# A change to a kernel

A Trainium2 kernel in raw Bass. Each change is traced through the code before it is run; then its result is given, and at the end why.

## The inputs

The reference program's inputs, by name, type and shape:

~~~text
x: float32 [128, 128, 256]
adj: int32 [128, 128, 128]
L0_gnn_W_fc: float32 [32, 256]
L0_gnn_W_attn: float32 [1, 64]
L1_gnn_attn_w: float32 [3, 512]
L1_gnn_attn_b: float32 [3]
L1_gnn_W1: float32 [3, 256, 1024]
L1_gnn_b1: float32 [3, 1024]
L1_gnn_W2: float32 [3, 1024, 256]
L1_gnn_b2: float32 [3, 256]
L1_gnn_g1: float32 [3, 256]
L1_gnn_beta1: float32 [3, 256]
L1_gnn_g2: float32 [3, 256]
L1_gnn_beta2: float32 [3, 256]
~~~

## The kernel

This version passes the check below. Parts that the changes do not touch are left out, as marked.

~~~python
from contextlib import ExitStack
import concourse.bass as bass
from concourse import mybir
ALU = mybir.AluOpType
ACT = mybir.ActivationFunctionType
AX = mybir.AxisListType.X
F32 = mybir.dt.float32
F32R = mybir.dt.float32r
BF16 = mybir.dt.bfloat16
I32 = mybir.dt.int32
P = 128
T = 4
# ... lines 13 to 18 left out
    def nth(self, unit, per=1, j=None):
        return unit * per + (per if j is None else j) + self.off * per
    def nth0(self, group, per=1, j=None):
        return group * per + (per if j is None else j) + self.off0 * per
def build(nc, x, adj, w_fc, w_attn0, attn_w, attn_b, w1, b1, w2, b2, g1, beta1, g2, beta2, out):
    B, N, D = x.shape
    L = w1.shape[0]
    F = w1.shape[2]
    O = w_fc.shape[0]
    K1 = D // P
    C = F // P
# ... lines 30 to 35 stand in the diff
        return n % PER // CH
    def group(n):
        return n // PER * CH + n % CH
    x_u = x.rearrange("(g t) n d -> g n t d", t=T)
    adj_u = adj.rearrange("(g t) n m -> g n t m", t=T)
    out_u = out.rearrange("(g t) n d -> g n t d", t=T)
    xs_u = nc.dram_tensor("x_scratch", (L * G, P, T, D), F32, kind="Internal").ap()
    r_u = nc.dram_tensor("r_scratch", (G, P, T, D), F32, kind="Internal").ap()
    m_u = nc.dram_tensor("m_scratch", (G, P, T, P // 2), I32, kind="Internal").ap()
    ctx = ExitStack()
    with ctx:
        def sb(name, shape, dt=F32):
            return ctx.enter_context(nc.sbuf_tensor(name, shape, dt))
        def sem(name):
            return ctx.enter_context(nc.semaphore(name))
# ... lines 51 to 57 left out
        g2_row = sb("g2_row", [P, L, D])
        beta2_row = sb("beta2_row", [P, L, D])
        aw_row = sb("aw_row", [P, L, 2 * D])
        ab_col = sb("ab_col", [P, L])
# ... lines 62 to 65 left out
        v_row = sb("v_row", [P, 2, D])
        ident = sb("ident", [P, P])
        ident_b = sb("ident_b", [P, P], BF16)
# ... lines 69 to 71 left out
        xb = [sb(f"xb{i}", [P, T, D]) for i in range(2)]
# ... lines 73 to 75 left out
        g_hi = sb("g_hi", [P, C, T * P], F32R)
        g_lo = sb("g_lo", [P, C, T * P], F32R)
        e1 = sb("e1", [P, T, P])
        e2 = sb("e2", [P, T, P])
        et = sb("et", [P, T, P])
        wfc = et[0:O, :, :].rearrange("p t m -> p (t m)")[:, 0:D]
        ub = sb("ub", [P, T, D])
# ... lines 83 to 92 stand in the diff
        rinv = sb("rinv", [P, T])
        st1 = sb("st1", [P, T, 6])
        mv1 = sb("mv1", [P, T, 2])
        ve1 = sb("ve1", [P, T])
        rs1 = sb("rs1", [P, T])
        st2 = sb("st2", [P, T, 6])
        mv2 = sb("mv2", [P, T, 2])
        ve2 = sb("ve2", [P, T])
        rs2 = sb("rs2", [P, T])
        xin = [sb(f"xin{i}", [P, T, D]) for i in range(2)]
        h0 = [sb(f"h0_{i}", [P, T, D]) for i in range(2)]
        elu_e = vb
        elu_r = sb("elu_r", [P, T, D])
        et0 = sb("et0", [P, T, P])
        m0 = sb("m0", [P, T, P], BF16)
        dots0 = sb("dots0", [P, 2, T])
        small0 = sb("small0", [P, 5, T])
        cc0 = sb("cc0", [P, 2, T])
# ... lines 111 to 113 left out
        mv3 = sb("mv3", [P, T, 2])
        ve3 = sb("ve3", [P, T])
        rs3 = sb("rs3", [P, T])
        nm3 = sb("nm3", [P, T])
        st4 = sb("st4", [P, T, 6])
        mv4 = sb("mv4", [P, T, 2])
        ve4 = sb("ve4", [P, T])
        rs4 = sb("rs4", [P, T])
        nm4 = sb("nm4", [P, T])
# ... lines 123 to 131 stand in the diff
        zeroed = sem("zeroed")
        ident_ready = sem("ident_ready")
# ... lines 134 to 139 left out
        adj_in = sem("adj_in")
        x_in = sem("x_in")
        y_out = sem("y_out")
        r_in = sem("r_in")
        m_in = sem("m_in")
# ... lines 145 to 150 stand in the diff
        dots_ready = sem("dots_ready")
        scores_ready = sem("scores_ready")
        max_steps = sem("max_steps")
        cc_ready = sem("cc_ready")
        e12_ready = sem("e12_ready")
        e_ready = sem("e_ready")
        rinv_ready = sem("rinv_ready")
        et_ps = sem("et_ps")
        et_ready = sem("et_ready")
        agg_done = sem("agg_done")
        u_done = sem("u_done")
        st1_ready = sem("st1_ready")
        mv1_ready = sem("mv1_ready")
        ve1_ready = sem("ve1_ready")
        rs1_ready = sem("rs1_ready")
        z_ready = sem("z_ready")
        h_scaled = sem("h_scaled")
        h_ready = sem("h_ready")
        zt_ps = sem("zt_ps")
        zt_hi_ready = sem("zt_hi_ready")
        zt_lo_ready = sem("zt_lo_ready")
        ff1_done = sem("ff1_done")
# ... lines 173 to 178 stand in the diff
        mv2_ready = sem("mv2_ready")
        ve2_ready = sem("ve2_ready")
        rs2_ready = sem("rs2_ready")
        z2_ready = sem("z2_ready")
        xo_scaled = sem("xo_scaled")
        xo_shifted = sem("xo_shifted")
        xo_ready = sem("xo_ready")
        masks0_ready = sem("masks0_ready")
        dots0_ready = sem("dots0_ready")
        scores0_ready = sem("scores0_ready")
        max0_steps = sem("max0_steps")
        cc0_ready = sem("cc0_ready")
        e12_0_ready = sem("e12_0_ready")
        e0_ready = sem("e0_ready")
        rinv0_ready = sem("rinv0_ready")
        et0_ps = sem("et0_ps")
        et0_ready = sem("et0_ready")
        agg0_done = sem("agg0_done")
        elu_parts = sem("elu_parts")
        elu_sum = sem("elu_sum")
        x1_ready = sem("x1_ready")
        st3_ready = sem("st3_ready")
        mv3_ready = sem("mv3_ready")
        ve3_ready = sem("ve3_ready")
        rs3_ready = sem("rs3_ready")
        nm3_ready = sem("nm3_ready")
        x_made = sem("x_made")
        st4_ready = sem("st4_ready")
        mv4_ready = sem("mv4_ready")
        ve4_ready = sem("ve4_ready")
        rs4_ready = sem("rs4_ready")
        nm4_ready = sem("nm4_ready")
        h0_ready = sem("h0_ready")
# ... lines 212 to 221 stand in the diff
        def middle(s):
# ... lines 223 to 245 stand in the diff
        def _(sp):
            def spread(v):
# ... lines 248 to 272 left out
                    sp.dma_start(raw2[l % 2][k][:, :, :], w2[l].rearrange("(c p) d -> p c d", p=P)[
                        :, k * HC:(k + 1) * HC, :]).then_inc(w_in[l], 16)
# ... lines 275 to 285 stand in the diff
                    sp.dma_start(m1[(s + 3) % 2][:, :, :].bitcast(I32), pick(m_u, st, group(s + 3))).then_inc(m_in, 16)
                    if layer(s + 3) == 0 and (group(s + 3) < CH or group(s + 3) == G - 1):
                        sp.wait_ge(h_out, 16 * st.nth0(group(s + 3)))
                    if live(s + 1):
# ... lines 290 to 323 stand in the diff
            sp.wait_ge(h_out, 16 * G)
            sp.wait_ge(m_out, 16 * G)
        @block.tensor
        def _(pe):
# ... lines 328 to 332 left out
            for l in range(L):
                pe.wait_ge(w_in[l], 16 * 2 * K1)
                for c in range(C):
                    for k in range(K1):
                        mm = pe.matmul(ps_u[0][:, l * C + c:l * C + c + 1],
                                       raw1[l % 2][k].rearrange("p t d -> p (t d)")[:, c * P:(c + 1) * P],
                                       beta1_col[:, l, k:k + 1], start=(k == 0), stop=(k == K1 - 1))
                mm.then_inc(b1_ps, 1)
            pe.wait_ge(b1_ready, 1)
# ... lines 342 to 356 stand in the diff
                    pe.matmul(ps_u[t // 2][:, t % 2 * D:(t % 2 + 1) * D], weights[:, t, :], rows[:, t, :],
# ... lines 358 to 363 stand in the diff
                        return
# ... lines 365 to 398 stand in the diff
                    if late(s - 1) is not None:
                        pe.wait_ge(elu_parts, st.nth0(late(s - 1)))
                    if live(s):
                        pe.wait_ge(zt_lo_ready, st.nth(s))
                    aggregate(et, xb[(s + 1) % 2], agg_done)
                hidden(1)
# ... lines 405 to 417 stand in the diff
                    pe.wait_ge(z_ready, st.nth(s + 1))
                    for k in range(K1):
                        for t in range(T):
# ... lines 421 to 448 stand in the diff
            for l in range(L):
                act.wait_ge(const_in, 16 * 12)
                act.wait_ge(w_in[l], 16 * 2 * K1)
                for k in range(K1):
                    act.activation(w1_hi[:, l, k, :], raw1[l % 2][k].rearrange("p t d -> p (t d)"), ACT.Copy,
                                   scale=g1_col[:, l, k:k + 1]).then_inc(w_hi_ready, 1)
                    act.activation(w2_hi[:, l, k * HC:(k + 1) * HC, :], raw2[l % 2][k][:, :, :],
# ... lines 456 to 464 stand in the diff
            def norm_relu(dst, src, rs, nm):
                for t in range(T):
                    a = act.activation(dst[:, t, :], src[:, t, :], ACT.Relu, bias=nm[:, t:t + 1], scale=rs[:, t:t + 1])
# ... lines 468 to 486 stand in the diff
                        a = act.activation(zt_hi[:, k, :], ps_u[k][:, :], ACT.Copy)
# ... lines 488 to 501 stand in the diff
                        src = ps_u[t // 2][:, t % 2 * D:(t % 2 + 1) * D]
                        act.activation(elu_e[:, t, :], src, ACT.Exp, scale=rinv0[:, t:t + 1])
                        a = act.activation(elu_r[:, t, :], src, ACT.Relu, scale=rinv0[:, t:t + 1])
                    a.then_inc(elu_parts, 1)
                if live(s + 2):
                    act.wait_ge(et_ps, st.nth(s + 2))
# ... lines 508 to 526 stand in the diff
            done = [0]
            def link(ins):
                done[0] += 1
                ins.then_inc(pro, 1)
                dve.wait_ge(pro, done[0])
# ... lines 532 to 536 left out
            for l in range(L):
                dve.wait_ge(w_in[l], 16 * 2 * K1)
                for k in range(K1):
                    dve.wait_ge(w_hi_ready, 2 * (K1 * l + k) + 1)
                    dve.scalar_tensor_tensor(out=w1_lo[:, l, k, :], in0=raw1[l % 2][k].rearrange("p t d -> p (t d)"),
                                             scalar=g1_col[:, l, k:k + 1], in1=w1_hi[:, l, k, :].bitcast(F32),
                                             op0=ALU.mult, op1=ALU.subtract).then_inc(w_ready, 1)
                    dve.wait_ge(w_hi_ready, 2 * (K1 * l + k) + 2)
                    dve.tensor_tensor(w2_lo[:, l, k * HC:(k + 1) * HC, :], raw2[l % 2][k][:, :, :],
                                      w2_hi[:, l, k * HC:(k + 1) * HC, :].bitcast(F32),
                                      ALU.subtract).then_inc(w_ready, 1)
# ... lines 548 to 555 stand in the diff
                    dve.tensor_scalar(sm[:, 1, :], dot[:, 0, :], per_head, None, ALU.add).then_inc(steps_sem, 1)
                dve.wait_ge(steps_sem, nth(u, 3, 1))
                dve.tensor_tensor(sm[:, 2, :], sm[:, 0, :], sm[:, 1, :], ALU.add).then_inc(steps_sem, 1)
                dve.wait_ge(steps_sem, nth(u, 3, 2))
                dve.scalar_tensor_tensor(out=sm[:, 3, :], in0=sm[:, 2, :], scalar=SLOPE, in1=sm[:, 2, :],
                                         op0=ALU.mult, op1=ALU.max).then_inc(steps_sem, 1)
                dve.wait_ge(steps_sem, nth(u, 3, 3))
                dve.tensor_tensor(cols[:, 0, :], sm[:, 1, :], sm[:, 3, :], ALU.subtract)
                dve.scalar_tensor_tensor(out=cols[:, 1, :], in0=sm[:, 1, :], scalar=SLOPE, in1=sm[:, 3, :],
                                         op0=ALU.mult, op1=ALU.subtract).then_inc(ready, 1)
# ... lines 566 to 573 left out
            def row_dots(nth, u, dot, rows, vec, ready):
                for t in range(T):
                    for j in range(2):
                        if t:
                            dve.wait_ge(ready, nth(u, 2 * T, 2 * t + j - 1))
                        dve.tensor_tensor_reduce(junk[:, j, :], rows[:, t, :], vec(j), 1.0, 0.0,
                                                 ALU.mult, ALU.add, dot[:, j, t:t + 1]).then_inc(ready, 1)
            def statistics(rows, st_t, ready):
                for t in range(T):
                    ins = dve.bn_stats(st_t[:, t, :], rows[:, t, :])
                ins.then_inc(ready, 1)
            def variance(nth, u, st_t, mv, ve, mv_ready, ve_ready):
                for t in range(T):
                    ins = dve.bn_aggr(mv[:, t, :], st_t[:, t, :])
# ... lines 588 to 644 stand in the diff
                    dve.wait_ge(scores_ready, st.nth(s + 2))
# ... lines 646 to 670 stand in the diff
                                             in0=elu_e.rearrange("p t d -> p (t d)"), scalar=1.0,
# ... lines 672 to 718 stand in the diff
            pool.memset(ident[:, :], 0.0).then_inc(zeroed, 1)
            pool.memset(ident_b[:, :], 0.0).then_inc(zeroed, 1)
            pool.wait_ge(zeroed, 2)
            for m in (ident, ident_b):
# ... lines 723 to 728 left out
            def all_graphs(row):
                return row.unsqueeze(1).to_broadcast((P, T, D))
            def take_waits():
                pool.tensor_tensor(spare[:, :], neg_half[:, 0:1], neg_half[:, 0:1], ALU.mult)
            def inverse_root(value, ve, rs, ve_ready, rs_ready):
                pool.wait_ge(ve_ready, value)
                pool.tensor_tensor(rs[:, :], ve[:, :], neg_half[:, :], ALU.pow).then_inc(rs_ready, 1)
# ... lines 736 to 760 stand in the diff
                    if live(s - 1):
                        pool.wait_ge(v_done, st.nth(s - 1, 2))
                    h = hb[(s + 1) % 2]
# ... lines 764 to 771 stand in the diff
                    if v0:
                        pool.wait_ge(scores0_ready, st.nth0(v0 - 1))
                    take_waits()
                    pool.tensor_scalar(m0[:, :, :], adj_i[:, :, :], 0.0, -BIG,
                                       ALU.is_equal, ALU.mult).then_inc(masks0_ready, 1)
                    pool.wait_ge(masks0_ready, st.nth0(v0))
                    pool.tensor_tensor(adj_i[:, :, :], adj_i[:, :, :], eye_i[:, :].unsqueeze(1).to_broadcast((P, T, P)),
                                       ALU.add).then_inc(masks_sum, 1)
                    pool.wait_ge(masks_sum, st.nth0(v0))
                    if v0:
                        pool.wait_ge(m_out, 16 * st.nth0(v0 - 1))
# ... lines 783 to 788 stand in the diff
def kernel(**inputs):
# ... lines 790 to 803 left out
~~~

## The check

Each version is built for the chip and then run in the instruction-level simulator with its race detector on. The run must end, and the outputs must be finite and agree with the reference within bounds. A version can fail by a data race, a semaphore race, a deadlock, NaN or inf, wrong values, a read of memory that it has not written, or a refusal by the build. The simulator fills memory that was never written with NaN and refuses most reads of bytes that still belong to an earlier tile.

## Change 1, to the kernel above

~~~diff
--- before.py
+++ after.py
@@ -30,6 +30,7 @@
     G = B // T
     CH = 8
     PER = L * CH
+    FILL = 7
     U = L * G
     assert N == P and K1 == 2 and C == 8 and L == 3 and G % CH == 0
     def layer(n):
@@ -83,10 +84,11 @@
         vb = sb("vb", [P, T, D])
         xo = sb("xo", [P, T, D])
         adj_i = sb("adj_i", [P, T, P], I32)
+        g_full = adj_i.rearrange("p t m -> p (t m)").bitcast(F32)
         m1 = [sb(f"m1_{i}", [P, T, P], BF16) for i in range(2)]
         m_new = sb("m_new", [P, T, P], BF16)
         dots = [sb(f"dots_{i}", [P, 2, T]) for i in range(2)]
-        junk = e2.rearrange("p t m -> p (t m)").rearrange("p (j d) -> p j d", j=2)
+        junk = ub
         small = sb("small", [P, 5, T])
         cc = sb("cc", [P, 2, T])
         rsum = sb("rsum", [P, T])
@@ -123,9 +125,11 @@
         HC = C // 2
         raw1 = [xb, [ub, vb]]
         raw2 = [hb, [xo, elu_r]]
-        bank = [ctx.enter_context(nc.psum_tensor(f"bank{i}", [P, 512], F32)) for i in range(5)]
-        ps_y = bank[3:5]
+        bank = [ctx.enter_context(nc.psum_tensor(f"bank{i}", [P, 512], F32)) for i in range(4)]
+        ps_y = bank[2:4]
+        turn = [0, 1, 2, 3, 0, 2, 1, 3]
         ps_s = ctx.enter_context(nc.psum_tensor("ps_s", [P, T * P], F32))
+        ps_s0 = ctx.enter_context(nc.psum_tensor("ps_s0", [P, T * P], F32))
         ps_u = [ctx.enter_context(nc.psum_tensor(f"ps_u{i}", [P, 512], F32)) for i in range(2)]
         const_in = sem("const_in")
         w_in = [sem(f"w_in{l}") for l in range(L)]
@@ -145,6 +149,7 @@
         m_out = sem("m_out")
         h_out = sem("h_out")
         xin_in = sem("xin_in")
+        xr_in = sem("xr_in")
         r_out = sem("r_out")
         masks_sum = sem("masks_sum")
         masks_ready = sem("masks_ready")
@@ -173,6 +178,7 @@
         g_hi_ready = sem("g_hi_ready")
         gelu_done = sem("gelu_done")
         g_lo_ready = sem("g_lo_ready")
+        g_lo_pool = sem("g_lo_pool")
         ff2_done = sem("ff2_done")
         v_done = sem("v_done")
         st2_ready = sem("st2_ready")
@@ -212,10 +218,10 @@
         def live(u):
             return 0 <= u < U
         def early_step(v):
-            return v - 6 if v < CH else 2 + L * (v - CH)
-        stage_of = {early_step(v) + j: {} for v in range(G) for j in range(3)}
+            return v - FILL if v < CH else 2 + L * (v - CH)
+        stage_of = {early_step(v) + j: {} for v in range(G) for j in range(4)}
         for v in range(G):
-            for j in range(3):
+            for j in range(4):
                 stage_of[early_step(v) + j][j] = v
         def early(s):
             return stage_of.get(s, {}).get(0)
@@ -223,23 +229,31 @@
             return stage_of.get(s, {}).get(1)
         def late(s):
             return stage_of.get(s, {}).get(2)
-        def slot(v):
-            return v % 2 if v < CH else 0
-        def before(v):
-            return next((w for w in range(v - 1, -1, -1) if slot(w) == slot(v)), None)
+        def end(s):
+            return stage_of.get(s, {}).get(3)
+        def residual_x(v):
+            return xin[1] if v < CH else xin[0]
+        def made(v):
+            return xin[1] if v < CH else h0[v % 2]
+        POOL_LOW = (2, 5)
+        def low_done(eng, st, s, c):
+            own = [b for b in range(c + 1) if b in POOL_LOW]
+            eng.wait_ge(g_lo_ready, st.nth(s, C - len(POOL_LOW), c + 1 - len(own)))
+            if own:
+                eng.wait_ge(g_lo_pool, st.nth(s, len(POOL_LOW), len(own)))
         def pick(units, st, u):
             if isinstance(st.off, int):
                 return units[u]
             return units[bass.ds(st.off0 + u, 1)].rearrange("o n t d -> (o n) t d")
         def steps(eng, body):
-            for s in range(-6, PER):
+            for s in range(-FILL, PER):
                 body(Step(s))
             n = G // CH - 2
             with eng.Fori(0, n) as i:
                 i = nc.s_assert_within(i, 0, n - 1, skip_runtime_bounds_check_because="the loop ends before n")
                 for s in range(PER, 2 * PER):
                     body(Step(s, i * PER, i * CH))
-            for s in range(U - PER, U + 1):
+            for s in range(U - PER, U + 2):
                 body(Step(s))
         block = ctx.enter_context(nc.Block())
         @block.sync
@@ -275,11 +289,13 @@
             sp.wait_ge(w_hi_ready, 2 * K1 * L)
             def body(st):
                 s = st.s
-                v = early(s)
-                if v is not None:
-                    if v:
-                        sp.wait_ge(masks_ready, st.nth0(v - 1))
-                    sp.dma_start(adj_i[:, :, :], pick(adj_u, st, v)).then_inc(adj_in, 16)
+                v0, v2, v3 = early(s), late(s), end(s)
+                if v0 is not None:
+                    if v0 > CH:
+                        sp.wait_ge(x1_ready, st.nth0(v0 - 1))
+                    elif v0:
+                        sp.wait_ge(h0_ready, st.nth0(v0 - 1))
+                    sp.dma_start(xin[0][:, :, :], pick(x_u, st, v0)).then_inc(xin_in, 16)
                 if live(s + 3):
                     if live(s + 2):
                         sp.wait_ge(scores_ready, st.nth(s + 2))
@@ -290,34 +306,36 @@
                         sp.wait_ge(u_done, st.nth(s + 1))
                     sp.dma_start(xb[(s + 3) % 2][:, :, :],
                                  pick(xs_u, st, layer(s + 3) * G + group(s + 3))).then_inc(x_in, 16)
-                if live(s - 1):
-                    sp.wait_ge(xo_ready, st.nth(s - 1))
-                    l, g = layer(s - 1), group(s - 1)
+                if live(s - 2):
+                    if s >= PER and live(s + 4) and layer(s + 4) == 0 and group(s + 4) % CH == CH - 1:
+                        sp.wait_ge(h_out, 16 * st.nth0(group(s + 4)))
+                    sp.wait_ge(xo_ready, st.nth(s - 2))
+                    l, g = layer(s - 2), group(s - 2)
                     dst = pick(out_u, st, g) if l == L - 1 else pick(xs_u, st, (l + 1) * G + g)
                     sp.dma_start(dst, xo[:, :, :]).then_inc(y_out, 16)
-                if live(s) and layer(s) == L - 1:
-                    sp.dma_start(xin[1][:, :, :], pick(r_u, st, group(s))).then_inc(r_in, 16)
-                v = late(s)
-                if v is not None:
-                    sp.wait_ge(x1_ready, st.nth0(v))
-                    sp.dma_start(pick(r_u, st, v), elu_r[:, :, :]).then_inc(r_out, 16)
-                v = early(s)
-                if v is not None:
-                    if v and v <= CH:
-                        sp.wait_ge(st4_ready, st.nth0(v - 1))
-                    if before(v) is not None:
-                        sp.wait_ge(x1_ready, st.nth0(before(v)))
-                    sp.dma_start(xin[slot(v)][:, :, :], pick(x_u, st, v)).then_inc(xin_in, 16)
-                v = early(s)
-                if v is not None:
-                    sp.wait_ge(masks_ready, st.nth0(v))
-                    sp.dma_start(pick(m_u, st, v), m_new[:, :, :].bitcast(I32)).then_inc(m_out, 16)
-                v = late(s)
-                if v is not None:
-                    sp.wait_ge(r_out, 16 * st.nth0(v))
-                    sp.wait_ge(m_out, 16 * st.nth0(v))
-                    sp.wait_ge(x_made, st.nth0(v))
-                    sp.dma_start(pick(xs_u, st, v), h0[slot(v)][:, :, :]).then_inc(h_out, 16)
+                if live(s - 1) and layer(s - 1) == L - 1:
+                    sp.dma_start(xin[1][:, :, :], pick(r_u, st, group(s - 1))).then_inc(r_in, 16)
+                if v0 is not None:
+                    if live(s):
+                        sp.wait_ge(g_lo_pool, st.nth(s, 2))
+                    if v0:
+                        sp.wait_ge(masks_ready, st.nth0(v0 - 1))
+                    sp.dma_start(adj_i[:, :, :], pick(adj_u, st, v0)).then_inc(adj_in, 16)
+                if v3 is not None:
+                    sp.wait_ge(r_out, 16 * st.nth0(v3))
+                    sp.wait_ge(m_out, 16 * st.nth0(v3))
+                    sp.wait_ge(x_made, st.nth0(v3))
+                    sp.dma_start(pick(xs_u, st, v3), made(v3)[:, :, :]).then_inc(h_out, 16)
+                if v2 is not None and v2 < CH:
+                    if v2:
+                        sp.wait_ge(h_out, 16 * st.nth0(v2 - 1))
+                    sp.dma_start(xin[1][:, :, :], pick(x_u, st, v2)).then_inc(xr_in, 16)
+                if v0 is not None:
+                    sp.wait_ge(masks_ready, st.nth0(v0))
+                    sp.dma_start(pick(m_u, st, v0), m_new[:, :, :].bitcast(I32)).then_inc(m_out, 16)
+                if v2 is not None:
+                    sp.wait_ge(x1_ready, st.nth0(v2))
+                    sp.dma_start(pick(r_u, st, v2), elu_r[:, :, :]).then_inc(r_out, 16)
             steps(sp, body)
             sp.wait_ge(y_out, 16 * U)
             sp.wait_ge(r_out, 16 * G)
@@ -342,15 +360,20 @@
             pe.wait_ge(w_ready, 2 * K1 * L)
             pe.wait_ge(w_hi_ready, 2 * K1 * L)
             pe.wait_ge(ident_ready, 2)
-            def score_rows(mask, dot, done):
-                for t in range(T):
-                    pe.matmul(ps_s[:, t * P:(t + 1) * P], dot[:, 1, t:t + 1].to_broadcast((P, P)), ident[:, :],
+            def score_rows(scores, mask, dot, done):
+                for t in range(T):
+                    pe.matmul(scores[:, t * P:(t + 1) * P], dot[:, 1, t:t + 1].to_broadcast((P, P)), ident[:, :],
                               is_transpose=True, start=(t == 0), stop=True, skip_group_check=True)
-                pe.matmul(ps_s[:, :], ident_b[:, :], mask.rearrange("p t m -> p (t m)"),
+                pe.matmul(scores[:, :], ident_b[:, :], mask.rearrange("p t m -> p (t m)"),
                           start=False, stop=True, skip_group_check=True).then_inc(done, 1)
-            def turn_weights(done):
-                for t in range(T):
-                    mm = pe.transpose(ps_s[:, t * P:(t + 1) * P], e1[:, t, :], ident[:, :])
+            def bank_read(st, s, c):
+                if c in POOL_LOW:
+                    pe.wait_ge(gelu_done, st.nth(s, C, c + 1))
+                else:
+                    pe.wait_ge(g_lo_ready, st.nth(s, C - 2, c + 1 - sum(b < c for b in POOL_LOW)))
+            def turn_weights(dst, done):
+                for t in range(T):
+                    mm = pe.transpose(dst[:, t * P:(t + 1) * P], e1[:, t, :], ident[:, :])
                 mm.then_inc(done, 1)
             def aggregate(weights, rows, done):
                 for t in range(T):
@@ -358,6 +381,7 @@
                               start=True, stop=True).then_inc(done, 1)
             def body(st):
                 s = st.s
+                v1, v2 = middle(s), late(s)
                 l = layer(s)
                 def hidden(c):
                     if not live(s):
@@ -365,34 +389,33 @@
                     if c == 0:
                         pe.wait_ge(zt_hi_ready, st.nth(s))
                         pe.wait_ge(zt_lo_ready, st.nth(s))
-                    if c in (3, 4) and live(s - 1):
-                        pe.wait_ge(v_done, st.nth(s - 1, 2, c - 2))
-                    if c >= 5:
-                        pe.wait_ge(g_lo_ready, st.nth(s, C, c - 4))
+                    if bank[turn[c]] in ps_y and c < 4 and live(s - 1):
+                        pe.wait_ge(v_done, st.nth(s - 1, 2, turn[c] - 1))
+                    if c >= 4:
+                        bank_read(st, s, turn[:4].index(turn[c]))
                     n = 0
                     for k in range(K1):
                         for w, z in ((w1_hi, zt_hi), (w1_hi, zt_lo), (w1_lo, zt_hi)):
-                            mm = pe.matmul(bank[c % 5][:, :], w[:, l, k, c * P:(c + 1) * P], z[:, k, :],
+                            mm = pe.matmul(bank[turn[c]][:, :], w[:, l, k, c * P:(c + 1) * P], z[:, k, :],
                                            start=(n == 0), stop=(n == 3 * K1 - 1))
                             n += 1
                     mm.then_inc(ff1_done, 1)
                 def second(r):
                     if not live(s):
                         return
+                    if r in (0, 2):
+                        bank_read(st, s, 5 if r == 0 else 7)
                     for c in range(C):
                         if r == 0:
-                            pe.wait_ge(g_lo_ready, st.nth(s, C, max(c + 1, 4)))
-                        if r == 2 and c == 0:
-                            pe.wait_ge(g_lo_ready, st.nth(s, C))
+                            low_done(pe, st, s, c)
                         y = ps_y[r // 2][:, r % 2 * D:(r % 2 + 1) * D]
                         for n, (g, w) in enumerate(((g_hi, w2_hi), (g_hi, w2_lo), (g_lo, w2_hi))):
                             mm = pe.matmul(y, g[:, c, r * P:(r + 1) * P], w[:, l, c, :],
                                            start=(c == 0 and n == 0), stop=(c == C - 1 and n == 2))
                     mm.then_inc(ff2_done, 1)
-                v2 = late(s)
                 if v2 is not None:
                     pe.wait_ge(e0_ready, st.nth0(v2))
-                    turn_weights(et0_ps)
+                    turn_weights(ps_s0, et0_ps)
                 hidden(0)
                 if live(s + 1):
                     pe.wait_ge(et_ready, st.nth(s + 1))
@@ -405,13 +428,15 @@
                 if live(s + 2):
                     pe.wait_ge(dots_ready, st.nth(s + 2, 2 * T))
                     pe.wait_ge(m_in, 16 * st.nth(s + 2))
-                    if v2 is not None:
-                        pe.wait_ge(et0_ready, st.nth0(v2))
-                    elif middle(s - 1) is not None:
-                        pe.wait_ge(e12_0_ready, st.nth0(middle(s - 1)))
                     if live(s + 1):
                         pe.wait_ge(et_ready, st.nth(s + 1))
-                    score_rows(m1[s % 2][:, :, :], dots[s % 2], scores_ready)
+                    score_rows(ps_s, m1[s % 2][:, :, :], dots[s % 2], scores_ready)
+                if v1 is not None:
+                    pe.wait_ge(dots0_ready, st.nth0(v1, 2 * T))
+                    pe.wait_ge(masks0_ready, st.nth0(v1))
+                    if v1:
+                        pe.wait_ge(et0_ready, st.nth0(v1 - 1))
+                    score_rows(ps_s0, m0[:, :, :], dots0, scores0_ready)
                 for c in range(2, C):
                     hidden(c)
                 if live(s + 1):
@@ -421,28 +446,19 @@
                             mm = pe.transpose(ps_u[k][:, t * P:(t + 1) * P], ub[:, t, k * P:(k + 1) * P], ident[:, :])
                     mm.then_inc(zt_ps, 1)
                 second(0)
-                second(1)
                 if v2 is not None:
                     pe.wait_ge(et0_ready, st.nth0(v2))
                     if live(s + 1):
                         pe.wait_ge(zt_lo_ready, st.nth(s + 1))
                     elif late(s - 1) is not None:
                         pe.wait_ge(elu_parts, st.nth0(late(s - 1)))
-                    aggregate(et0, h0[slot(v2)], agg0_done)
+                    aggregate(et0, h0[v2 % 2], agg0_done)
+                second(1)
                 second(2)
                 if live(s + 2):
                     pe.wait_ge(e_ready, st.nth(s + 2))
-                    turn_weights(et_ps)
+                    turn_weights(ps_s, et_ps)
                 second(3)
-                v1 = middle(s)
-                if v1 is not None:
-                    pe.wait_ge(dots0_ready, st.nth0(v1, 2 * T))
-                    pe.wait_ge(masks0_ready, st.nth0(v1))
-                    if live(s + 2):
-                        pe.wait_ge(et_ready, st.nth(s + 2))
-                    elif v2 is not None:
-                        pe.wait_ge(et0_ready, st.nth0(v2))
-                    score_rows(m0[:, :, :], dots0, scores0_ready)
             steps(pe, body)
         @block.scalar
         def _(act):
@@ -456,9 +472,9 @@
                                    ACT.Copy).then_inc(w_hi_ready, 1)
             act.wait_ge(w_ready, 2 * K1 * L)
             act.wait_ge(b1_ready, 1)
-            def exps(cols):
-                for t in range(T):
-                    src = ps_s[:, t * P:(t + 1) * P]
+            def exps(scores, cols):
+                for t in range(T):
+                    src = scores[:, t * P:(t + 1) * P]
                     act.activation(e1[:, t, :], src, ACT.Exp, bias=cols[:, 0, t:t + 1])
                     a = act.activation(e2[:, t, :], src, ACT.Exp, bias=cols[:, 1, t:t + 1], scale=SLOPE)
                 return a
@@ -468,19 +484,28 @@
                 return a
             def body(st):
                 s = st.s
-                v0, v1, v2 = early(s), middle(s), late(s)
+                v0, v1, v2, v3 = early(s), middle(s), late(s), end(s)
                 if v2 is not None:
                     act.wait_ge(et0_ps, st.nth0(v2))
                     if v2:
                         act.wait_ge(agg0_done, st.nth0(v2 - 1, T))
-                    act.activation(et0.rearrange("p t m -> p (t m)"), ps_s[:, :], ACT.Copy).then_inc(et0_ready, 1)
+                    act.activation(et0.rearrange("p t m -> p (t m)"), ps_s0[:, :], ACT.Copy).then_inc(et0_ready, 1)
                 if live(s):
                     for c in range(C):
                         act.wait_ge(ff1_done, st.nth(s, C, c + 1))
+                        block_in = bank[turn[c]][:, :]
                         bias = b1_eff[:, layer(s), c:c + 1]
-                        act.activation(g_hi[:, c, :], bank[c % 5][:, :], ACT.Gelu, bias=bias).then_inc(g_hi_ready, 1)
-                        act.wait_ge(g_hi_ready, st.nth(s, C, c + 1))
-                        act.activation(bank[c % 5][:, :], bank[c % 5][:, :], ACT.Gelu, bias=bias).then_inc(gelu_done, 1)
+                        act.activation(g_hi[:, c, :], block_in, ACT.Gelu, bias=bias).then_inc(g_hi_ready, 1)
+                        if c not in POOL_LOW:
+                            act.wait_ge(g_hi_ready, st.nth(s, C, c + 1))
+                            full = block_in
+                        else:
+                            full = g_full
+                            if c == POOL_LOW[0] and early(s - 1) is not None:
+                                act.wait_ge(masks_ready, st.nth0(early(s - 1)))
+                            elif c == POOL_LOW[1]:
+                                act.wait_ge(g_lo_pool, st.nth(s, 2, 1))
+                        act.activation(full, block_in, ACT.Gelu, bias=bias).then_inc(gelu_done, 1)
                 if live(s + 1):
                     act.wait_ge(zt_ps, st.nth(s + 1))
                     for k in range(K1):
@@ -488,14 +513,24 @@
                     a.then_inc(zt_hi_ready, 1)
                 if live(s + 2):
                     act.wait_ge(cc_ready, st.nth(s + 2))
-                    exps(cc).then_inc(e12_ready, 1)
+                    exps(ps_s, cc).then_inc(e12_ready, 1)
+                if v3 is not None:
+                    act.wait_ge(nm3_ready, st.nth0(v3))
+                    norm_relu(made(v3), elu_r, rs3, nm3).then_inc(x_made, 1)
+                if v0 is not None:
+                    act.wait_ge(nm4_ready, st.nth0(v0))
+                    if v0 >= 2:
+                        act.wait_ge(agg0_done, st.nth0(v0 - 2, T))
+                    if v0 >= CH + 2:
+                        act.wait_ge(h_out, 16 * st.nth0(v0 - 2))
+                    norm_relu(h0[v0 % 2], xin[0], rs4, nm4).then_inc(h0_ready, 1)
                 if v2 is not None:
                     act.wait_ge(rinv0_ready, st.nth0(v2))
                     if v2:
                         act.wait_ge(r_out, 16 * st.nth0(v2 - 1))
                         act.wait_ge(x_made, st.nth0(v2 - 1))
                     if live(s - 1):
-                        act.wait_ge(xo_scaled, st.nth(s - 1))
+                        act.wait_ge(z2_ready, st.nth(s - 1))
                     for t in range(T):
                         if t % 2 == 0:
                             act.wait_ge(agg0_done, st.nth0(v2, T, t + 2))
@@ -508,19 +543,11 @@
                     if live(s + 1):
                         act.wait_ge(agg_done, st.nth(s + 1, T))
                     act.activation(et.rearrange("p t m -> p (t m)"), ps_s[:, :], ACT.Copy).then_inc(et_ready, 1)
-                if v2 is not None:
-                    act.wait_ge(nm3_ready, st.nth0(v2))
-                    norm_relu(h0[slot(v2)], elu_r, rs3, nm3).then_inc(x_made, 1)
                 if v1 is not None:
                     act.wait_ge(cc0_ready, st.nth0(v1))
                     if live(s + 2):
                         act.wait_ge(et_ps, st.nth(s + 2))
-                    exps(cc0).then_inc(e12_0_ready, 1)
-                if v0 is not None:
-                    act.wait_ge(nm4_ready, st.nth0(v0))
-                    if before(v0) is not None:
-                        act.wait_ge(h_out, 16 * st.nth0(before(v0)))
-                    norm_relu(h0[slot(v0)], xin[slot(v0)], rs4, nm4).then_inc(h0_ready, 1)
+                    exps(ps_s0, cc0).then_inc(e12_0_ready, 1)
             steps(act, body)
         @block.vector
         def _(dve):
@@ -548,8 +575,8 @@
             dve.wait_ge(b1_ps, L)
             dve.tensor_tensor(b1_eff.rearrange("p l c -> p (l c)"), ps_u[0][:, 0:L * C],
                               b1_col.rearrange("p l c -> p (l c)"), ALU.add).then_inc(b1_ready, 1)
-            def branch_biases(nth, u, sm, dot, cols, per_head, steps_sem, ready):
-                dve.tensor_reduce(sm[:, 0, :], ps_s.rearrange("p (t m) -> p t m", t=T), AX, ALU.max)
+            def branch_biases(nth, u, scores, sm, dot, cols, per_head, steps_sem, ready):
+                dve.tensor_reduce(sm[:, 0, :], scores.rearrange("p (t m) -> p t m", t=T), AX, ALU.max)
                 if per_head is None:
                     dve.tensor_copy(sm[:, 1, :], dot[:, 0, :]).then_inc(steps_sem, 1)
                 else:
@@ -588,57 +615,45 @@
                 ins.then_inc(mv_ready, 1)
                 dve.wait_ge(mv_ready, nth(u))
                 dve.tensor_scalar(ve[:, :], mv[:, :, 1], EPS, None, ALU.add).then_inc(ve_ready, 1)
-            def normalise(rows, mv, rs, ready):
-                for t in range(T):
-                    ins = dve.tensor_scalar(rows[:, t, :], rows[:, t, :], mv[:, t, 0:1], rs[:, t:t + 1],
+            def normalise(dst, rows, mv, rs, ready):
+                for t in range(T):
+                    ins = dve.tensor_scalar(dst[:, t, :], rows[:, t, :], mv[:, t, 0:1], rs[:, t:t + 1],
                                             ALU.subtract, ALU.mult)
                 ins.then_inc(ready, 1)
             def body(st):
                 s = st.s
-                v0, v1, v2 = early(s), middle(s), late(s)
+                v0, v1, v2, v3 = early(s), middle(s), late(s), end(s)
                 def g_low(c):
-                    if not live(s):
-                        return
-                    dve.wait_ge(gelu_done, st.nth(s, C, c + 1))
-                    dve.tensor_tensor(g_lo[:, c, :], bank[c % 5][:, :], g_hi[:, c, :].bitcast(F32),
-                                      ALU.subtract).then_inc(g_lo_ready, 1)
-                def residual(half):
-                    if live(s + 1):
-                        if half == 0 and live(s):
-                            dve.wait_ge(h_ready, st.nth(s))
-                            dve.wait_ge(zt_ps, st.nth(s))
-                        dve.wait_ge(agg_done, st.nth(s + 1, T, 2 * half + 2))
-                        for t in range(2 * half, 2 * half + 2):
-                            ins = dve.scalar_tensor_tensor(
-                                out=ub[:, t, :], in0=ps_u[t // 2][:, t % 2 * D:(t % 2 + 1) * D],
-                                scalar=rinv[:, t:t + 1], in1=xb[(s + 1) % 2][:, t, :], op0=ALU.mult, op1=ALU.add)
-                        if half:
-                            ins.then_inc(u_done, 1)
+                    if live(s) and c not in POOL_LOW:
+                        dve.wait_ge(gelu_done, st.nth(s, C, c + 1))
+                        dve.tensor_tensor(g_lo[:, c, :], bank[turn[c]][:, :], g_hi[:, c, :].bitcast(F32),
+                                          ALU.subtract).then_inc(g_lo_ready, 1)
                 if live(s - 1):
                     dve.wait_ge(h_ready, st.nth(s - 1))
-                    if live(s - 2):
-                        dve.wait_ge(xo_scaled, st.nth(s - 2))
-                    if late(s - 1) is not None:
-                        dve.wait_ge(x1_ready, st.nth0(late(s - 1)))
                     for r in range(2):
                         dve.wait_ge(ff2_done, st.nth(s - 1, T, 2 * r + 2))
                         dve.tensor_tensor(vb[:, 2 * r:2 * r + 2, :], ps_y[r].rearrange("p (t d) -> p t d", d=D),
                                           hb[(s - 1) % 2][:, 2 * r:2 * r + 2, :], ALU.add).then_inc(v_done, 1)
-                    dve.wait_ge(v_done, st.nth(s - 1, 2))
-                    statistics(vb, st2, st2_ready)
-                    dve.wait_ge(st2_ready, st.nth(s - 1))
                 g_low(0)
-                residual(0)
-                g_low(1)
-                residual(1)
-                if live(s - 1):
-                    variance(st.nth, s - 1, st2, mv2, ve2, mv2_ready, ve2_ready)
-                g_low(2)
                 if live(s + 1):
+                    if live(s):
+                        dve.wait_ge(h_ready, st.nth(s))
+                        dve.wait_ge(zt_ps, st.nth(s))
+                    if live(s + 2):
+                        dve.wait_ge(dots_ready, st.nth(s + 2, 2 * T))
+                    if early(s - 1) is not None:
+                        dve.wait_ge(dots0_ready, st.nth0(early(s - 1), 2 * T))
+                    for t in range(T):
+                        if t % 2 == 0:
+                            dve.wait_ge(agg_done, st.nth(s + 1, T, t + 2))
+                        ins = dve.scalar_tensor_tensor(
+                            out=ub[:, t, :], in0=ps_u[t // 2][:, t % 2 * D:(t % 2 + 1) * D],
+                            scalar=rinv[:, t:t + 1], in1=xb[(s + 1) % 2][:, t, :], op0=ALU.mult, op1=ALU.add)
+                    ins.then_inc(u_done, 1)
                     dve.wait_ge(u_done, st.nth(s + 1))
                     statistics(ub, st1, st1_ready)
                     dve.wait_ge(st1_ready, st.nth(s + 1))
-                g_low(3)
+                g_low(1)
                 if live(s + 1):
                     variance(st.nth, s + 1, st1, mv1, ve1, mv1_ready, ve1_ready)
                 if live(s + 2):
@@ -646,25 +661,58 @@
                     if live(s + 1):
                         dve.wait_ge(e12_ready, st.nth(s + 1))
                     l2 = layer(s + 2)
-                    branch_biases(st.nth, s + 2, small, dots[s % 2], cc, ab_col[:, l2:l2 + 1], max_steps, cc_ready)
+                    branch_biases(st.nth, s + 2, ps_s, small, dots[s % 2], cc, ab_col[:, l2:l2 + 1], max_steps, cc_ready)
+                g_low(3)
+                if live(s + 1):
+                    dve.wait_ge(rs1_ready, st.nth(s + 1))
+                    normalise(ub, ub, mv1, rs1, z_ready)
                 g_low(4)
                 if live(s - 1):
-                    dve.wait_ge(rs2_ready, st.nth(s - 1))
-                    normalise(vb, mv2, rs2, z2_ready)
-                g_low(5)
-                if live(s + 1):
-                    dve.wait_ge(rs1_ready, st.nth(s + 1))
-                    normalise(ub, mv1, rs1, z_ready)
+                    dve.wait_ge(v_done, st.nth(s - 1, 2))
+                    statistics(vb, st2, st2_ready)
+                    dve.wait_ge(st2_ready, st.nth(s - 1))
                 g_low(6)
+                if live(s - 1):
+                    variance(st.nth, s - 1, st2, mv2, ve2, mv2_ready, ve2_ready)
                 g_low(7)
+                if v3 is not None:
+                    dve.wait_ge(rs3_ready, st.nth0(v3))
+                    dve.scalar_tensor_tensor(out=nm3[:, :], in0=mv3[:, :, 0], scalar=-1.0, in1=rs3[:, :],
+                                             op0=ALU.mult, op1=ALU.mult).then_inc(nm3_ready, 1)
                 if live(s + 1):
                     dve.wait_ge(zt_hi_ready, st.nth(s + 1))
                     for k in range(K1):
                         ins = dve.tensor_tensor(zt_lo[:, k, :], ps_u[k][:, :], zt_hi[:, k, :].bitcast(F32),
                                                 ALU.subtract)
                     ins.then_inc(zt_lo_ready, 1)
+                if live(s - 1):
+                    dve.wait_ge(rs2_ready, st.nth(s - 1))
+                    if live(s - 2):
+                        dve.wait_ge(y_out, 16 * st.nth(s - 2))
+                    normalise(xo, vb, mv2, rs2, z2_ready)
+                if v0 is not None:
+                    dve.wait_ge(xin_in, 16 * st.nth0(v0))
+                    statistics(xin[0], st4, st4_ready)
+                    dve.wait_ge(st4_ready, st.nth0(v0))
                 if live(s + 2):
                     weights(st.nth, s + 2, rsum, rinv, e12_ready, e_ready, rinv_ready)
+                if v0 is not None:
+                    variance(st.nth0, v0, st4, mv4, ve4, mv4_ready, ve4_ready)
+                if v1 is not None:
+                    dve.wait_ge(scores0_ready, st.nth0(v1))
+                    branch_biases(st.nth0, v1, ps_s0, small0, dots0, cc0, None, max0_steps, cc0_ready)
+                if live(s + 3):
+                    dve.wait_ge(x_in, 16 * st.nth(s + 3))
+                    if live(s + 1):
+                        dve.wait_ge(h_scaled, st.nth(s + 1))
+                        dve.wait_ge(zt_ps, st.nth(s + 1))
+                    l3 = layer(s + 3)
+                    row_dots(st.nth, s + 3, dots[(s + 3) % 2], xb[(s + 3) % 2],
+                             lambda j: aw_row[:, l3, j * D:(j + 1) * D], dots_ready)
+                if v0 is not None:
+                    dve.wait_ge(rs4_ready, st.nth0(v0))
+                    dve.scalar_tensor_tensor(out=nm4[:, :], in0=mv4[:, :, 0], scalar=-1.0, in1=rs4[:, :],
+                                             op0=ALU.mult, op1=ALU.mult).then_inc(nm4_ready, 1)
                 if v2 is not None:
                     dve.wait_ge(elu_parts, st.nth0(v2))
                     dve.scalar_tensor_tensor(out=elu_e.rearrange("p t d -> p (t d)"),
@@ -672,47 +720,24 @@
                                              in1=elu_r.rearrange("p t d -> p (t d)"),
                                              op0=ALU.min, op1=ALU.add).then_inc(elu_sum, 1)
                     dve.wait_ge(elu_sum, st.nth0(v2))
+                    if v2 < CH:
+                        dve.wait_ge(xr_in, 16 * st.nth0(v2))
                     dve.scalar_tensor_tensor(out=elu_r.rearrange("p t d -> p (t d)"),
                                              in0=elu_e.rearrange("p t d -> p (t d)"), scalar=-1.0,
-                                             in1=xin[slot(v2)].rearrange("p t d -> p (t d)"),
+                                             in1=residual_x(v2).rearrange("p t d -> p (t d)"),
                                              op0=ALU.add, op1=ALU.add).then_inc(x1_ready, 1)
                     dve.wait_ge(x1_ready, st.nth0(v2))
                     statistics(elu_r, st3, st3_ready)
-                if v0 is not None:
-                    dve.wait_ge(xin_in, 16 * st.nth0(v0))
-                    if v2 is not None:
-                        dve.wait_ge(st3_ready, st.nth0(v2))
-                    statistics(xin[slot(v0)], st4, st4_ready)
-                    dve.wait_ge(st4_ready, st.nth0(v0))
-                elif v2 is not None:
                     dve.wait_ge(st3_ready, st.nth0(v2))
-                if live(s + 3):
-                    dve.wait_ge(x_in, 16 * st.nth(s + 3))
-                    l3 = layer(s + 3)
-                    row_dots(st.nth, s + 3, dots[(s + 3) % 2], xb[(s + 3) % 2],
-                             lambda j: aw_row[:, l3, j * D:(j + 1) * D], dots_ready)
-                elif v0 is not None or v2 is not None:
                     dve.tensor_copy(small0[:, 4, :], neg_half[:, :])
-                if v2 is not None:
                     variance(st.nth0, v2, st3, mv3, ve3, mv3_ready, ve3_ready)
-                if v0 is not None:
-                    variance(st.nth0, v0, st4, mv4, ve4, mv4_ready, ve4_ready)
-                if v1 is not None:
-                    dve.wait_ge(scores0_ready, st.nth0(v1))
-                    branch_biases(st.nth0, v1, small0, dots0, cc0, None, max0_steps, cc0_ready)
-                if v2 is not None:
-                    dve.wait_ge(rs3_ready, st.nth0(v2))
-                    dve.scalar_tensor_tensor(out=nm3[:, :], in0=mv3[:, :, 0], scalar=-1.0, in1=rs3[:, :],
-                                             op0=ALU.mult, op1=ALU.mult).then_inc(nm3_ready, 1)
-                if v0 is not None:
-                    dve.wait_ge(rs4_ready, st.nth0(v0))
-                    dve.scalar_tensor_tensor(out=nm4[:, :], in0=mv4[:, :, 0], scalar=-1.0, in1=rs4[:, :],
-                                             op0=ALU.mult, op1=ALU.mult).then_inc(nm4_ready, 1)
                 if v1 is not None:
                     weights(st.nth0, v1, rsum0, rinv0, e12_0_ready, e0_ready, rinv0_ready)
                 if v0 is not None:
                     dve.wait_ge(h0_ready, st.nth0(v0))
-                    row_dots(st.nth0, v0, dots0, h0[slot(v0)], lambda j: v_row[:, j, :], dots0_ready)
+                    if live(s + 3):
+                        dve.wait_ge(dots_ready, st.nth(s + 3, 2 * T))
+                    row_dots(st.nth0, v0, dots0, h0[v0 % 2], lambda j: v_row[:, j, :], dots0_ready)
             steps(dve, body)
         @block.gpsimd
         def _(pool):
@@ -736,25 +761,28 @@
             def body(st):
                 s = st.s
                 v0, v2 = early(s), late(s)
-                if live(s - 1):
-                    inverse_root(st.nth(s - 1), ve2, rs2, ve2_ready, rs2_ready)
-                if live(s + 1):
-                    inverse_root(st.nth(s + 1), ve1, rs1, ve1_ready, rs1_ready)
-                if live(s - 1):
-                    l = layer(s - 1)
+                if live(s - 2):
+                    l = layer(s - 2)
                     last = l == L - 1
-                    pool.wait_ge(z2_ready, st.nth(s - 1))
-                    if live(s - 2):
-                        pool.wait_ge(y_out, 16 * st.nth(s - 2))
-                    pool.tensor_tensor(xo[:, :, :], vb[:, :, :], all_graphs(g2_row[:, l, :]),
+                    pool.wait_ge(z2_ready, st.nth(s - 2))
+                    pool.tensor_tensor(xo[:, :, :], xo[:, :, :], all_graphs(g2_row[:, l, :]),
                                        ALU.mult).then_inc(xo_scaled, 1)
-                    pool.wait_ge(xo_scaled, st.nth(s - 1))
+                    pool.wait_ge(xo_scaled, st.nth(s - 2))
                     pool.tensor_tensor(xo[:, :, :], xo[:, :, :], all_graphs(beta2_row[:, l, :]),
                                        ALU.add).then_inc(xo_shifted if last else xo_ready, 1)
                     if last:
-                        pool.wait_ge(xo_shifted, st.nth0(group(s - 1)))
-                        pool.wait_ge(r_in, 16 * st.nth0(group(s - 1)))
+                        pool.wait_ge(xo_shifted, st.nth0(group(s - 2)))
+                        pool.wait_ge(r_in, 16 * st.nth0(group(s - 2)))
                         pool.tensor_tensor(xo[:, :, :], xo[:, :, :], xin[1][:, :, :], ALU.add).then_inc(xo_ready, 1)
+                if live(s + 1):
+                    inverse_root(st.nth(s + 1), ve1, rs1, ve1_ready, rs1_ready)
+                if live(s):
+                    for c in POOL_LOW:
+                        pool.wait_ge(gelu_done, st.nth(s, C, c + 1))
+                        pool.tensor_tensor(g_lo[:, c, :], g_full, g_hi[:, c, :].bitcast(F32),
+                                           ALU.subtract).then_inc(g_lo_pool, 1)
+                if live(s - 1):
+                    inverse_root(st.nth(s - 1), ve2, rs2, ve2_ready, rs2_ready)
                 if live(s + 1):
                     l = layer(s + 1)
                     pool.wait_ge(z_ready, st.nth(s + 1))
@@ -764,8 +792,6 @@
                     pool.tensor_tensor(h[:, :, :], ub[:, :, :], all_graphs(g1_row[:, l, :]), ALU.mult).then_inc(h_scaled, 1)
                     pool.wait_ge(h_scaled, st.nth(s + 1))
                     pool.tensor_tensor(h[:, :, :], h[:, :, :], all_graphs(bb_row[:, l, :]), ALU.add).then_inc(h_ready, 1)
-                if v2 is not None:
-                    inverse_root(st.nth0(v2), ve3, rs3, ve3_ready, rs3_ready)
                 if v0 is not None:
                     inverse_root(st.nth0(v0), ve4, rs4, ve4_ready, rs4_ready)
                     pool.wait_ge(adj_in, 16 * st.nth0(v0))
@@ -783,6 +809,8 @@
                     take_waits()
                     pool.tensor_scalar(m_new[:, :, :], adj_i[:, :, :], 0.0, -BIG,
                                        ALU.is_le, ALU.mult).then_inc(masks_ready, 1)
+                if v2 is not None:
+                    inverse_root(st.nth0(v2), ve3, rs3, ve3_ready, rs3_ready)
             steps(pool, body)
 _INS = ["x", "adj", "L0_gnn_W_fc", "L0_gnn_W_attn", "L1_gnn_attn_w", "L1_gnn_attn_b", "L1_gnn_W1", "L1_gnn_b1",
         "L1_gnn_W2", "L1_gnn_b2", "L1_gnn_g1", "L1_gnn_beta1", "L1_gnn_g2", "L1_gnn_beta2"]
~~~

### Trace

**Step 1. Hunks in order.**
- `FILL = 7`: one more fill step.
- `g_full` views `adj_i` as fp32; `junk` moves from `e2` to `ub`.
- PSUM: four `bank` tiles, `turn`, and a new `ps_s0`, for 4+1+1+2 = 8 banks.
- New semaphores `xr_in` and `g_lo_pool`.
- Four stages instead of three (`end`); `residual_x`, `made`, `POOL_LOW`, `low_done`; steps run to U+1.
- SP: x, adj, h_out and residual loads reordered; y_out moves to s-2.
- PE: scores for `dots0` move into `ps_s0`; bank reuse goes by `turn`.
- Act: chunks 2 and 5 gelu into `g_full`; `x_made` moves to `end`; h0 buffers alternate.
- DVE: reordered; `normalise` writes `xo`.
- Pool: scales `xo` in place and makes `g_lo` for chunks 2 and 5.

**Step 2. The schedule.** `early_step` gives v=0..7 at -7..0, v=8 at 2, v=9 at 5, v=10 at 8. So end(3)=7, end(5)=8, end(8)=9. From v=9 on, the end of v-1 shares a step with the early stage of v.

**Step 3. Are the four FF banks reused safely?** Chunks use banks 0,1,2,3,0,2,1,3.
- Chunk 4 waits for g_lo_ready 1 (chunk 0).
- Chunk 5 takes bank 2 after gelu_done 3. Pool reads `g_full`, not the bank, so that suffices.
- Chunk 6 waits for 2 and chunk 7 for 3 (DVE order 0,1,3,4,6,7).
- `second(0)` writes bank 2 after gelu_done 6; `second(2)` writes bank 3 after g_lo_ready 6.
- Chunks 2 and 3 of the next step wait for v_done 1 and 2, since `turn[c] - 1` is 1 and 2.

GpSimd never touches PSUM, which the Trainium skill's PSUM page forbids.

**Step 4. `g_full` over `adj_i`.** At s=0, Act's chunk 2 waits for masks_ready of early(-1)=6. Chunk 5 waits for g_lo_pool 1. SP loads adj 7 only after `sp.wait_ge(g_lo_pool, st.nth(s, 2))`. At s=1 Act waits for masks_ready of 7. Across steps with no adj load, PE's `low_done` puts Pool's chunk-5 read before the next ff1. This alias is ordered.

**Step 5. `junk` in `ub`.** Row dots of s+3 wait for h_scaled and zt_ps of s+1, the two readers of `ub` on other engines. The next write of `ub` waits for dots_ready(s+2) and dots0_ready(early(s-1)). The early dots follow `dve.wait_ge(dots_ready, st.nth(s + 3, 2 * T))`; before s=-3 no unit uses `ub`. The setup use of `ub` as raw1 by Act and PE ends behind the w_hi_ready and b1_ps waits.

**Step 6. `ps_s0`, `e1` and `e2`.** PE scores of v1 wait for et0_ready(v1-1). Act's `exps(ps_s0, cc0)` waits for et_ps(s+2), after which e1 and e2 are free. The next step's first Act wait is et0_ps, which covers the next overwrite of e1. Nothing is open here.

**Step 7. `xin` and `xo`.** xin[0] reloads after h0_ready(v0-1) for v0≤8, else after x1_ready(v0-1); v=9 waits for x1_ready(8), the residual reader. xin[1] takes xr for v2 only after h_out(v2-1), so the x_made data has left. The r_in loads start with unit 16, long after h_out(7), which SP waits for at s=4. `normalise` into `xo` waits for y_out(s-2), issued in the same SP step after Pool's xo_ready(s-2).

**Step 8. Does the order deadlock?** At s=0, SP stops for g_lo_pool(0,2). Pool needs gelu 5, hence PE's hidden(5). PE needs dots_ready(2) and m_in(2), both from s=-1, and dots0_ready(6), also from s=-1. x_made(4) needs nm3(4), whose rs3 came from Pool at s=-1. Act's h0_ready(7) needs adj-free work only: xin_in(7) is SP's first DMA of the step. No cycle appears.

**Step 9. The alternating h0 buffers.** From v=8, `made(v)` is `h0[v % 2]`. `h_out(8)` reads h0[0] and is issued at s=5; `h_out(9)` reads h0[1] and is issued at s=8. Act at s=8, v0=10, overwrites h0[0] after
`act.wait_ge(h_out, 16 * st.nth0(v0 - 2))`, which is 16·9 = 144.
Can increments other than those of `h_out(8)` meet it? In the same Act step, earlier, stands `norm_relu(made(v3), elu_r, rs3, nm3).then_inc(x_made, 1)` with v3=9. SP issues `h_out(9)` after r_out(9), m_out(9) and x_made(9). None of these comes after Act's wait for 144.

**Step 10. Does anything else order `h_out(8)` before `h_out(9)`?** SP's other h_out waits in its steps are these:
- the xb load wait, for layer 0 with group<8 or G-1: at s=5..8 the loaded units are 8..11, layer 1, so none;
- the new wait at `s >= PER`, not reached;
- the v2 wait, only for v2<8.

So no `h_out` wait of SP stands between the two DMAs on this one semaphore. Its base is 128; were both in flight, sixteen increments drawn from both could make 144 while part of `h_out(8)` is still reading h0[0]. The Trainium skill's DMA page warns of exactly this: a shared semaphore's count can be filled by the later DMA's early engines, and completion is not FIFO per issuing engine.

The removed code did not have this. It waited for `before(v0)`, and the next x_made followed that Act wait. Its `st4_ready` wait likewise held back the next xin load. The pattern repeats at v0=11, 12 and so on up to 16, and again at later groups such as v0=18.

**Step 11. Remaining places.** Group 15's load at s=28 follows the h_out wait at s=27; group 14's at s=27 follows u_done(28), which comes after h0_ready(16) and so after Act's wait for h_out(14). r_in, xr_in, xin_in and m_out each have their earlier DMA observed before the next is issued. The new Pool subtract takes fp32 SBUF operands.

**Step 12. Weighing.** The one open place is Act's h_out wait from v0=10 on. In time, `h_out(8)` most likely lands three steps early, so values would come out right. A detector that works from ordering would report the wait if it does not take the increments of `h_out(8)` and `h_out(9)` as ordered. The dependent overwrite of h0[0] would be a data race only as a consequence. A semaphore race is the forecast; the doubt is whether the detector treats one queue's DMAs as ordered.

Verdict before the run: it fails with a semaphore race (chance of passing: 25 in 100).

### Result

The version failed with a data race.

~~~text
RaceCondition: Single-core race (core 0)
READ(rinv) without proper synchronization with prior op WRITE(rinv) which is DVE instruction #7972, but this READ is only synchronized with DVE instructions through #7971.
Prior Instruction I-31166 : DVE Reciprocal wait:S[e_ready]>=96 out=[dt.float32@rinv_set:[[4, 128], [1, 4]]] in=[dt.float32@rsum_set:[[4, 128], [1, 4]]]  update:S[rinv_ready]++1
Current Instruction I-31177 : DVE TensorScalarPtr wait:S[agg_done]>=382 out=[dt.float32@ub_set:[[1024, 128], [1, 256]]] in=[dt.float32@ps_u0_set:[[512, 128], [1, 256]], dt.float32@rinv_set:[[4, 128], [1, 1]], dt.float32@xb1_set:[[1024, 128], [1, 256]]] op0=AluOpType.mult reverse0=False op1=AluOpType.add reverse1=False apply_transpose=False is_tensor_scalar_addr=False is_scalar_tensor_tensor=True is_tensor_tensor_scan=False negate_second_output=False 
~~~

## Trying a fix

The message names two DVE instructions: #7972, the Reciprocal writing rinv after e_ready 96, and the ub sum reading rinv after agg_done 382 = 95·4 + 2. Both belong to unit 95, the last. The Reciprocal runs at s=93, the sum at s=94. At s=93 `row_dots` is absent because live(96) is false, and no early group remains. At s=94 `if live(s + 2)` drops the dots_ready wait. The removed `residual` followed `dve.wait_ge(v_done, st.nth(s - 1, 2))`, a later DVE instruction; the change moved that wait below the sum. agg_done reaches DVE only through e_ready, from #7971. The repair is an unconditional wait for the Reciprocal's own rinv_ready. No other printed rinv or rinv0 reader has this slip. A second line closes the shared h_out count of steps 9 and 10.

~~~diff
--- before.py
+++ after.py
@@ -323,4 +323,6 @@
                     sp.dma_start(adj_i[:, :, :], pick(adj_u, st, v0)).then_inc(adj_in, 16)
                 if v3 is not None:
+                    if v3:
+                        sp.wait_ge(h_out, 16 * st.nth0(v3 - 1))
                     sp.wait_ge(r_out, 16 * st.nth0(v3))
                     sp.wait_ge(m_out, 16 * st.nth0(v3))
@@ -644,4 +646,5 @@
                     if early(s - 1) is not None:
                         dve.wait_ge(dots0_ready, st.nth0(early(s - 1), 2 * T))
+                    dve.wait_ge(rinv_ready, st.nth(s + 1))
                     for t in range(T):
                         if t % 2 == 0:
~~~

For unit 95 the new wait asks rinv_ready for 96, the Reciprocal's own increment; the next unit's Reciprocal always follows the wait on DVE. The h_out wait asks only for a DMA issued at an earlier step, so h_out(9) cannot add to Act's 144. Neither wait can close a cycle, and no memory is added. The risk is another self-ordering gap in steps 94 to 97, which the first message hid, or a semaphore race elsewhere. Chance of passing: 74 in 100.

The patched version failed with a data race.

~~~text
RaceCondition: Single-core race (core 0)
WRITE(vb) without proper synchronization with prior op READ(vb) which is DVE instruction #8009, but this WRITE is only synchronized with DVE instructions through #8006.
Prior Instruction I-31323 : DVE TensorScalarPtr wait:S[y_out]>=1488 out=[dt.float32@xo_set:[[1024, 128], [1, 256]]] in=[dt.float32@vb_set:[[1024, 128], [1, 256]], dt.float32@mv2_set:[[8, 128], [1, 1]], dt.float32@rs2_set:[[4, 128], [1, 1]]] op0=AluOpType.subtract reverse0=False op1=AluOpType.mult reverse1=False apply_transpose=False is_tensor_scalar_addr=False is_scalar_tensor_tensor=False is_tensor_tensor_scan=False negate_second_output=False 
[cut]
~~~

### A second try, on top of the first

The first fault is gone: the run now passes unit 95's ub sum and shows a second self-ordering gap. y_out 1488 is 16·93, so #8009 is the first `normalise(xo, vb, mv2, rs2, z2_ready)` instruction of s=94, unit 93. The message is cut before the writer, which is likely the vb sum of unit 94 at s=95. That sum waits for h_ready and ff2_done, and ff2_done brings in DVE only up to g_low(7), which counts as #8006: two zt_lo subtracts stand between. Earlier steps have `weights` or `row_dots` waits after the normalise; s=94 has neither. The change removed the xo_scaled wait, which through Pool's z2_ready wait covered this read. The repair is a wait for z2_ready of s-2 before the sum. It covers mv2 reads too.

~~~diff
--- before.py
+++ after.py
@@ -633,4 +633,6 @@
                 if live(s - 1):
                     dve.wait_ge(h_ready, st.nth(s - 1))
+                    if live(s - 2):
+                        dve.wait_ge(z2_ready, st.nth(s - 2))
                     for r in range(2):
                         dve.wait_ge(ff2_done, st.nth(s - 1, T, 2 * r + 2))
~~~

The last normalise instruction of the previous step raises z2_ready, so the vb sum at s=95 and at s=96 follows every vb read, and so does the later mv2 write. DVE has already issued that increment, so no cycle arises, and the next one comes after the wait. In the tail st2 is covered by mv2_ready, ve2 by rs2_ready and xo by y_out. What remains is an unseen semaphore race or a wrong value. Chance of passing: 83 in 100.

The patched version passed the check.

The pass confirms both DVE waits: the rinv race went after the first try, and `vb` after the second. The patch cures both. The second message is cut before its writer, so the `vb` sum of unit 94 is inferred from the code, and the pass fits it. The body of `weights` is left out; the first message shows that its Reciprocal waits for `e_ready` on DVE. Every reordering of the change stays. The `h_out` line, which no run tested alone, makes each end-stage store wait for the previous one to land; for v up to 8 SP's other `h_out` waits already did so. No message named that count. The printed lines show no further place to mend. The patched version was not run on a chip.

## Why change 1 failed

The rule is that a DVE read needs a wait or an explicit drain that reaches its DVE producer; queue order on one engine does not supply it. The second run shows the same rule for a DVE write over bytes that an earlier DVE instruction reads. Before the change, waits on `v_done` and `xo_scaled` protected these lines. The Trainium skill's VectorE page agrees that same-engine order does not make a read after a write safe, but measured that one intervening DVE op removes the staleness; two `vb` adds and `g_low(0)` intervene before the `rinv` read, so likely only the checker objects there (not run on a chip). For the `vb` rewrite, too, only the checker's report is at hand; no chip run shows wrong data.

The trace in hindsight. No step visited `rinv`. Step 1 dismissed the hunk as "DVE: reordered", and step 5 took the `dots_ready(s+2)` wait only for its effect on `junk`, ignoring that it stands under `if live(s + 2):`. Tracing the last trip with a residual add, s=94, would have shown the read of `rinv` with only `h_ready`, `zt_ps` and `agg_done` before it in its block.

Step 12 is false where it calls Act's `h_out` wait the one open place: the `rinv` read and the `vb` rewrite were open. Step 7 followed `normalise` only into `xo`, its output, and did not ask what had kept its input `vb` until it was read. Listing the removed waits before the `vb` adds would have raised that question.

The `h_out` finding of steps 9 and 10 is not what failed. The unpatched version ran past s=8 to s=94 with those lines and no report on them. The patched version has the extra wait, so its pass does not settle whether the check would object by the end of a run. The DMA page's warning about two DMAs in flight on one semaphore holds in general; whether these two can overlap on a chip was not run.

To carry over. When a reorder removes a wait or moves it below a later read or overwrite on the same engine, list every earlier DVE result and read it covered, and trace the last trips, where `live(...)` guards drop the waits that still cover them.
